# A change to a kernel

A Trainium2 kernel in raw Bass. Each change is traced through the code before it is run; then its result is given, and at the end why.

## The inputs

The reference program's inputs, by name, type and shape:

~~~text
x: float32 [3125, 256]
src: int32 [53125]
dst: int32 [53125]
edge_attr_64: float32 [53125, 64]
edge_type_16: int32 [53125]
edge_weight: float32 [53125]
L0_gnn_W1: float32 [256, 256]
L0_gnn_b1: float32 [256]
L0_gnn_W2: float32 [256, 256]
L0_gnn_b2: float32 [256]
L1_gnn_relvectors: float32 [16, 256]
L1_gnn_w_ih: float32 [768, 256]
L1_gnn_w_hh: float32 [768, 256]
L1_gnn_b_ih: float32 [768]
L1_gnn_b_hh: float32 [768]
L2_gnn_ln_g: float32 [256]
L2_gnn_ln_b: float32 [256]
L2_gnn_Wq: float32 [256, 256]
L2_gnn_bq: float32 [256]
L2_gnn_Wk: float32 [256, 256]
L2_gnn_bk: float32 [256]
L2_gnn_Wv: float32 [256, 256]
L2_gnn_bv: float32 [256]
L2_gnn_Wo: float32 [256, 256]
L2_gnn_bo: float32 [256]
L2_gnn_Wdk: float32 [256, 64]
L2_gnn_bdk: float32 [256]
L2_gnn_Wdv: float32 [256, 64]
L2_gnn_bdv: float32 [256]
L3_gnn_W: float32 [256, 256]
L3_gnn_b: float32 [256]
~~~

## The kernel

This version passes the check below. Parts that the changes do not touch are left out, as marked.

~~~python
from contextlib import ExitStack
import numpy as np
import concourse.bass as bass
import concourse.mybir as mybir
F32 = mybir.dt.float32
F16 = mybir.dt.float16
BF16 = mybir.dt.bfloat16
I32 = mybir.dt.int32
ALU = mybir.AluOpType
ACT = mybir.ActivationFunctionType
AX = mybir.AxisListType
P = 128
NODES = 3125
EDGES = 53125
D = 256
HALF = D // P
ATTR = 64
RELS = 16
NODE_TILES = -(-NODES // P)
NODES_P = NODE_TILES * P
EDGE_TILES = -(-EDGES // P)
EDGES_P = EDGE_TILES * P
NO_NODE = 4095
SEL_J = 4
SEL_P = EDGE_TILES // SEL_J
BUILD_W = 8
# ... lines 27 to 31 left out
BUILD_GROUPS = BUILD_BATCHES * BATCH_GROUPS
BUILD_STEPS = BUILD_GROUPS * BUILD_GROUP
BUILD_COLS = NODE_TILES * BUILD_W
SLOT_COLS = 256
REGION_COLS = (BUILD_GROUP + 2) * SLOT_COLS
ADJ_COLS = NODES_P + BUILD_GROUP * BUILD_W
BASE_BITS = 9
BASE_PACK = 1 << BASE_BITS
HIST_BITS = 5
HIST_PACK = 1 << HIST_BITS
EDGE_STEPS = EDGE_TILES + NODE_TILES - 1
CHUNK = 400
CHUNKS = NODES_P // CHUNK
RESTORED = 2
# ... lines 46 to 53 stand in the diff
class Chain:
    def __init__(self, engine, sem):
        self.engine, self.sem, self.n = engine, sem, 0
    def __call__(self, instruction):
        self.n += 1
        instruction.then_inc(self.sem, 1)
        self.engine.wait_ge(self.sem, self.n)
class Scope:
    def __init__(self, nc, name):
        self.nc, self.name, self.stack, self.semaphores = nc, name, ExitStack(), []
# ... lines 64 to 71 left out
    def sb(self, name, shape, dt=F32):
        return self.stack.enter_context(self.nc.sbuf_tensor(f"{self.name}_{name}", list(shape), dt))
    def ps(self, name, shape, dt=F32):
        return self.stack.enter_context(self.nc.psum_tensor(f"{self.name}_{name}", list(shape), dt))
    def sem(self, name):
        self.semaphores.append(self.nc.alloc_semaphore(name=f"{self.name}_{name}"))
        return self.semaphores[-1]
    def sems(self, name, n):
        return [self.sem(f"{name}{k}") for k in range(n)]
    def block(self):
        return self.stack.enter_context(self.nc.Block())
def prepare(nc, io, keep):
# ... lines 84 to 90 left out
    ROWS = EDGE_STEPS // SEL_J
    with Scope(nc, "prep") as sc:
# ... lines 93 to 96 left out
        wts, held_wts, angle, cut = (sc.sb(n, by_edge) for n in ("wts", "held_wts", "angle", "cut"))
# ... lines 98 to 121 left out
        rows = sc.sb("rows", [ROWS, SEL_J, P], F16)
# ... lines 123 to 135 left out
        counts = sc.sb("counts", [P, NODE_TILES * RELS])
# ... lines 137 to 139 left out
        sums = sc.ps("sums", [P, 8, 512])
        scale = PowerScale(sc, keep["x_scale"][:, :], sums[:, 3, :])
# ... lines 142 to 149 left out
        block = sc.block()
# ... lines 151 to 376 left out
        def _(pe):
# ... lines 378 to 396 left out
            for b in range(SEL_J):
                for j in range(SEL_J):
                    last = nc.tensor.matmul(sums[0:ROWS, 7, b * P:(b + 1) * P], pick_e[:, j, b * ROWS:(b + 1) * ROWS],
# ... lines 400 to 414 left out
            with pe.Fori(0, 5) as i:
                _, at = nc.values_load_multi_w_load_instructions(
# ... lines 417 to 424 left out
                for slot in range(2):
                    pe.wait_ge(hots, i * 4 + slot * 2 + 2)
                    pe.sem_inc(tick, 1)
                    for k in range(HIST_BATCH):
                        if k % HIST_GROUP == 0:
                            place_now = place_of(slot, k // HIST_GROUP)
                        last = nc.tensor.matmul(
# ... lines 432 to 434 left out
                    last.then_inc(used, 1)
            pe.wait_ge(used, 10)
            nc.tensor.matmul(hist_ps, zero[:, 0:P], zero[:, :], start=False, stop=True,
                             skip_group_check=True).then_inc(summed, 1)
            pe.wait_ge(moved_b, 2)
            scale.on_tensor(nc, pe, keep["ident"][:, :])
            pe.wait_ge(turned, 1)
            for g in range(turns):
                if g >= 2:
                    pe.wait_ge(turned_out, g - 1)
                for b in range(min(4, NODE_TILES - 4 * g)):
                    t = 4 * g + b
                    last = nc.tensor.transpose(sums[0:RELS, 1 + g % 2, b * P:(b + 1) * P],
                                               counts[:, t * RELS:(t + 1) * RELS], keep["ident"][:, :])
                last.then_inc(turned, 1)
def change_loops(nc, keep, how, looped):
    flat = keep["adj"][:, :, :].rearrange("p t d -> p (t d)")
    most = (NODE_TILES - 1) * (ADJ_COLS + P)
    blocks = flat[:, 0:most].rearrange("p (t d) -> p t d", d=ADJ_COLS + P)[:, :, 0:P]
    ones = keep["ident"][:, :].unsqueeze(1).broadcast_to([P, NODE_TILES - 1, P])
# ... lines 455 to 468 stand in the diff
                         stop=True).then_inc(self.spread, 1)
    def on_vector(self, nc, dve, own):
        dve.wait_ge(self.spread, 1)
        own(nc.vector.reduce_max(self.top[:, :], self.bank[:, 0:P], axis=AX.X))
        own(nc.vector.tensor_scalar(self.top[:, :], self.top[:, :], 2.0 ** -100, None, ALU.max))
        own(nc.vector.tensor_scalar(self.bits[:, :], self.top[:, :].bitcast(I32), 23, None, ALU.logical_shift_right))
        own(nc.vector.tensor_scalar(self.exponent[:, 0:1], self.bits[:, :], -1.0, 268.0, ALU.mult, ALU.add))
        own(nc.vector.tensor_scalar(self.exponent[:, 1:2], self.bits[:, :], 14.0, None, ALU.subtract))
        own(nc.vector.tensor_scalar(self.scales.bitcast(I32), self.exponent[:, :], 23, None, ALU.logical_shift_left))
def build_matrix(nc, io, keep):
    SLOTS = 2
    BATCHES = BUILD_BATCHES
    BODY = 4
    with Scope(nc, "build") as sc:
# ... lines 483 to 486 left out
        part = sc.ps("part", [P, 2, REGION_COLS])
        zeroed, cleared, rows_hot, cols_hot, summed, added, copied, looped, tick = (
            sc.sem(n) for n in ("zeroed", "cleared", "rows_hot", "cols_hot", "summed", "added", "copied",
                                "looped", "tick"))
        flat = part[:, :, :].rearrange("p r c -> p (r c)")
        adj = keep["adj"]
# ... lines 493 to 501 left out
        block = sc.block()
        @block.gpsimd
        def _(pool):
            nc.gpsimd.memset(zero[:, :], 0.0).then_inc(zeroed, 1)
            nc.gpsimd.memset(adj[:, :, 0:BUILD_W], 0.0).then_inc(cleared, 1)
        @block.vector
        def _(dve):
# ... lines 509 to 518 left out
            def add(n, g, columns):
# ... lines 520 to 525 left out
                at = adj[:, :, bass.ds(columns[g], BUILD_W)]
# ... lines 527 to 603 left out
def aggregate(nc, io, keep, name, source, scaled=False, relations=False, save=False, restore=False, scales=None,
              attr_peak=False, attr_split=None):
    SLOTS = 5
    with Scope(nc, name) as sc:
        grow, shrink = (NORMED_SCALE, 1.0 / NORMED_SCALE) if scales is None else (scales[:, 0:1], scales[:, 1:2])
        parts = sc.sb("parts", [P, NODE_TILES, 2, D], F16)
        raw = sc.sb("raw", [P, SLOTS, D])
        staged = sc.sb("staged", [P, HALF, CHUNK])
        ps = sc.ps("sums", [P, 2, HALF, 512])
        if relations:
            counts = sc.sb("counts", [RELS, CHUNK])
            vectors = sc.sb("vectors", [RELS, D])
# ... lines 616 to 618 left out
            attr_seen, chain_sem = sc.sem("attr_seen"), sc.sem("chain")
            attr_scale = PowerScale(sc, keep["attr_scale"][:, :], sc.ps("peak_ps", [P, 512]))
        if attr_split is not None:
            attr_raw, attr_parts = sc.sb("attr_raw", [P, SPLIT_COLS]), keep["attr_parts"]
# ... lines 623 to 625 left out
        prepared, high_done, low_done, summed, out0, out1, free, tick = (
            sc.sem(n) for n in ("prepared", "high_done", "low_done", "summed", "out0",
                                "out1", "free", "tick"))
        stored = sc.sems("stored", HALF)
        saved, restored = sc.sem("saved"), sc.sem("restored")
        block = sc.block()
        adj = keep["adj"]
        rows = source.rearrange("(t p) f -> t p f", p=P)
# ... lines 634 to 820 left out
                attr_scale.on_tensor(nc, pe, keep["ident"][:, :])
SLOTS = 5
ROUNDS = NODE_TILES // SLOTS
def each(engine, i, waits, emit, done, tick=None):
# ... lines 825 to 832 left out
        for to, source, _, _ in loads:
            sp.dma_start(to(k), source(k)).then_inc(loaded[k], 16)
    with sp.Fori(1, ROUNDS) as i:
        for to, source, free, ahead in loads:
# ... lines 837 to 841 left out
class Norm:
    def __init__(self, sc):
        self.stats = sc.sb("stats", [P, SLOTS, 6])
        self.mean_var = sc.sb("mean_var", [P, SLOTS, 2])
        self.spread = sc.sb("spread", [P, SLOTS])
        self.inverse = sc.sb("inverse", [P, SLOTS])
        self.power = sc.sb("power", [P, SLOTS])
        (self.stat_done, self.mean_done, self.spread_done, self.inverse_done, self.power_set,
         self.tick) = (sc.sem(n) for n in ("stat_done", "mean_done", "spread_done", "inverse_done", "power_set",
                                           "norm_tick"))
    def statistics(self, nc, dve, i, between=None):
        each(dve, i, [self.stat_done], lambda k: nc.vector.bn_aggr(self.mean_var[:, k, :], self.stats[:, k, :]),
             self.mean_done, self.tick)
        dve.wait_ge(self.mean_done, i * SLOTS + SLOTS)
        nc.vector.tensor_scalar(self.spread[:, :], self.mean_var[:, :, 1], LN_EPS, None,
                                ALU.add).then_inc(self.spread_done, 1)
        if between is not None:
            between()
        dve.wait_ge(self.inverse_done, i + 1)
    def on_vector(self, nc, dve, i, y, before, out, done, between=None):
        each(dve, i, [before], lambda k: nc.vector.bn_stats(self.stats[:, k, :], y(k)), self.stat_done)
        self.statistics(nc, dve, i, between)
        for k in range(SLOTS):
            nc.vector.tensor_scalar(out(k), y(k), self.mean_var[:, k, 0:1], self.inverse[:, k:k + 1], ALU.subtract,
                                    ALU.mult).then_inc(done, 1)
    def set_power(self, nc, pool):
        nc.gpsimd.memset(self.power[:, :], -0.5).then_inc(self.power_set, 1)
        pool.wait_ge(self.power_set, 1)
    def on_pool(self, nc, pool, i):
        pool.wait_ge(self.spread_done, i + 1)
        nc.gpsimd.tensor_tensor(self.inverse[:, :], self.spread[:, :], self.power[:, :],
                                ALU.pow).then_inc(self.inverse_done, 1)
def round_rows(a, i):
    return a[bass.ds(i * (SLOTS * P), SLOTS * P), :].rearrange("(k p) f -> p k f", p=P)
def finish_rounds(nc, pool, norm, stores, ready, ahead, stored, tick, norm_ahead=False):
# ... lines 877 to 883 left out
        pool.wait_ge(ready, i * SLOTS + SLOTS + ahead)
        pool.sem_inc(tick, 1)
        for dest, what in stores:
            pool.dma_start(round_rows(dest, i), what(i)).then_inc(stored, 16)
    if norm_ahead:
        pool.wait_ge(ready, ROUNDS * SLOTS + ahead)
# ... lines 890 to 895 stand in the diff
    with Scope(nc, name) as sc:
        w = sc.sb("w", [P, HALF, D])
        b = sc.sb("b", [P, D])
        agg = sc.sb("agg", [P, SLOTS, HALF, P])
        y = sc.sb("y", [P, SLOTS, D])
        result = sc.sb("result", [P, NODE_TILES, D])
        ps = sc.ps("ps", [P, SLOTS, 512])
        norm = Norm(sc) if residual is not None else None
        x = keep.get("rows_of_slots") if norm and relu else (sc.sb("x", [P, SLOTS, D]) if norm else None)
        loaded = sc.sems("loaded", SLOTS)
        consts, multiplied, biased, activated, ready, stored, tick = (
            sc.sem(n) for n in ("consts", "multiplied", "biased", "activated", "ready", "stored", "tick"))
        if scales is not None:
            peak_ps = sc.ps("peak_ps", [P, 512])
            scale = PowerScale(sc, scales, peak_ps)
            peaks = sc.sb("peaks", [P, ROUNDS])
            chain_sem, round_peak = sc.sem("chain"), sc.sem("round_peak")
        block = sc.block()
        dinv = lambda i, k: keep["dinv"][:, bass.ds(i * SLOTS + k, 1)]
# ... lines 915 to 919 left out
        def _(sp):
            sp.dma_start(w[:, :, :], weight.rearrange("(h p) n -> p h n", p=P)).then_inc(consts, 16)
            sp.dma_start(b[:, :], bias).then_inc(consts, 16)
            load_slots(sp, loads, loaded)
        @block.tensor
        def _(pe):
            pe.wait_ge(consts, 32)
            with pe.Fori(0, ROUNDS) as i:
                for k in range(SLOTS):
                    pe.wait_ge(loaded[k], i * (16 * len(loads)) + 16 * len(loads))
                    pe.sem_inc(tick, 1)
                    pe.wait_ge(biased, i * SLOTS + k + 1)
                    pe.sem_inc(tick, 1)
                    for h in range(HALF):
                        last = nc.tensor.matmul(ps[:, k, 0:D], agg[:, k, h, :], w[:, h, :], start=(h == 0),
# ... lines 935 to 937 left out
                scale.on_tensor(nc, pe, keep["ident"][:, :])
# ... lines 939 to 969 left out
        def _(pool):
            finish_rounds(nc, pool, norm, [(dest, lambda i: result[:, bass.ds(i * SLOTS, SLOTS), :])], ready, SLOTS,
                          stored, tick)
def gru_update(nc, io, keep):
    PS = 3
# ... lines 975 to 987 left out
        ps = sc.ps("ps", [P, PS, 2, 512])
        norm = Norm(sc)
        result = sc.sb("result", [P, NODE_TILES, D])
        agg_in, rows_in, x_in = sc.sems("agg_in", SLOTS), sc.sems("rows_in", SLOTS), sc.sems("x_in", SLOTS)
# ... lines 992 to 1000 left out
        bias_peak = sc.sb("bias_peak", [2, 1])
        w_scale = sc.sb("w_scale", [P, 2])
        scale = PowerScale(sc, w_scale[:, :], turned_ps[:, 0, :])
        dkv_in, scaled = sc.sem("dkv_in"), sc.sem("scaled")
        block = sc.block()
# ... lines 1006 to 1037 left out
                sp.dma_start(x_in_rows[:, k, :], tile_rows(io["x1"])(k)).then_inc(rows_in[k], 16)
                sp.dma_start(agg[:, k, :, :], agg_tiles(io)(k)).then_inc(agg_in[k], 16)
            for k in range(SLOTS):
                sp.dma_start(x[:, k, :], tile_rows(io["x1"])(k)).then_inc(x_in[k], 16)
# ... lines 1042 to 1046 left out
                                 tile_rows(io["x1"])(i * SLOTS + k)).then_inc(rows_in[k], 16)
# ... lines 1048 to 1053 left out
                    sp.dma_start(x[:, k, :], tile_rows(io["x1"])(i * SLOTS + k)).then_inc(x_in[k], 16)
        @block.tensor
        def _(pe):
            scale.on_tensor(nc, pe, keep["ident"][:, :])
            pe.wait_ge(scaled, 1)
            pe.wait_ge(consts, 64)
            def turn(i, k):
                pe.wait_ge(rows_in[k], i * 16 + 16)
                pe.sem_inc(tick, 1)
                pe.wait_ge(x_ready, i * SLOTS + k + (2 if k == 0 else 1))
                pe.sem_inc(tick, 1)
                for h in range(HALF):
                    last = nc.tensor.transpose(turned_ps[:, k % 2, h * P:(h + 1) * P], x_in_rows[:, k, h * P:(h + 1) * P],
                                               keep["ident"][:, :])
                last.then_inc(turned, 1)
# ... lines 1069 to 1159 left out
        def _(pool):
            finish_rounds(nc, pool, norm, [(io["x2"], lambda i: result[:, bass.ds(i * SLOTS, SLOTS), :])], ready, SLOTS,
                          stored, tick)
def attention_inputs(nc, io, keep):
    with Scope(nc, "qkv") as sc:
# ... lines 1165 to 1174 left out
        scale = PowerScale(sc, keep["q_scale"][:, :], turned_ps[:, 0, :])
        peaks = sc.sb("peaks", [P, ROUNDS])
        chain_sem, round_peak = sc.sem("chain"), sc.sem("round_peak")
        ps = sc.ps("ps", [P, 3, 2, 512])
        norm = Norm(sc)
        loaded, stored = sc.sems("loaded", SLOTS), sc.sem("stored")
        consts, normed, gained, shifted, turned, x_ready, multiplied, ready, tick, cleared = (
            sc.sem(n) for n in ("consts", "normed", "gained", "shifted", "turned", "x_ready", "multiplied", "ready",
                                "tick", "cleared"))
        block = sc.block()
        PS = 3
        @block.sync
        def _(sp):
            sp.dma_start(w[:, :, :], io["w_qkv"].rearrange("(h p) n -> p h n", p=P)).then_inc(consts, 16)
            sp.dma_start(b[:, :], io["b_qkv"]).then_inc(consts, 16)
            sp.dma_start(gain[:, :], io["ln_g"]).then_inc(consts, 16)
            sp.dma_start(shift[:, :], io["ln_b"]).then_inc(consts, 16)
            load_slots(sp, [(lambda k: x[:, k, :], tile_rows(io["x2"]), normed, 0)], loaded)
# ... lines 1193 to 1239 left out
            def turn(i, k):
                pe.wait_ge(shifted, i * SLOTS + k + 1)
                pe.sem_inc(tick, 1)
                pe.wait_ge(x_ready, i * SLOTS + k + (2 if k == 0 else 1))
                pe.sem_inc(tick, 1)
                for h in range(HALF):
                    last = nc.tensor.transpose(turned_ps[:, k % 2, h * P:(h + 1) * P], y[:, k, h * P:(h + 1) * P],
                                               keep["ident"][:, :])
                last.then_inc(turned, 1)
# ... lines 1249 to 1265 left out
            scale.on_tensor(nc, pe, keep["ident"][:, :])
# ... lines 1267 to 1278 left out
        def _(pool):
            nc.gpsimd.memset(keep["total"][:, :, :], 0.0).then_inc(cleared, 1)
            finish_rounds(nc, pool, norm, [(io["kv"], lambda i: result[:, bass.ds(i * SLOTS, SLOTS), :])],
                          ready, SLOTS, stored, tick, norm_ahead=True)
def attention_edges(nc, io, keep):
    G = 4
    U = 2 * G
    BODY = 50
    GROUPS = EDGE_STEPS // G
    LOOPS = -(-GROUPS // BODY)
    RING = 5
    LAST = (LOOPS - 1) * BODY
    TAIL = GROUPS - LAST
    ROUND = 2 * RING
    with Scope(nc, "edges") as outer:
        place = outer.sb("place", [P, EDGE_STEPS], F16)
        cut = outer.sb("cut", [P, EDGE_STEPS])
# ... lines 1296 to 1304 left out
            high_done, low_done, loaded = (sc.sem(n) for n in ("high_done", "low_done", "loaded"))
# ... lines 1306 to 1308 left out
            def _(sp):
                sp.dma_start(src_row[:, :], io["src_row"]).then_inc(loaded, 16)
                sp.dma_start(column[:, :], io["edge_columns"].rearrange("(o s) -> o s", o=1)).then_inc(loaded, 16)
                sp.dma_start(packed[:, :], io["edge_groups"].rearrange("(o s) -> o s", o=1)).then_inc(loaded, 16)
                sp.dma_start(place[:, :], io["edge_places"]).then_inc(loaded, 16)
                sp.dma_start(cut[:, :], io["edge_cuts"]).then_inc(loaded, 16)
                sp.dma_start(same[:, :], io["edge_same"]).then_inc(loaded, 16)
                sp.wait_ge(loaded, 96)
            @block.scalar
            def _(act):
                for at in tiles:
                    nc.scalar.activation(q_parts[:, at, 0, :], keep["q"][:, at, :], ACT.Identity,
                                         scale=keep["q_scale"][:, 0:1]).then_inc(high_done, 1)
            @block.vector
            def _(dve):
                def low(n):
                    at = tiles[n]
                    dve.wait_ge(high_done, n + 1)
                    nc.vector.scalar_tensor_tensor(q_parts[:, at, 1, :], keep["q"][:, at, :], keep["q_scale"][:, 0:1],
                                                   q_parts[:, at, 0, :], ALU.mult, ALU.subtract).then_inc(low_done, 1)
                for n in range(len(tiles)):
                    low(n)
# ... lines 1331 to 1374 left out
                def columns(first, count):
                    return nc.values_load_multi_w_load_instructions(
                        column[0:1, bass.ds(first * G, count * G)], engines=[mybir.EngineType.SP], min_val=0,
                        max_val=EDGES_P - P,
                        skip_runtime_bounds_check_because="the chip counted these tiles itself")[1]
# ... lines 1380 to 1527 left out
                def turn(g, m, value, more=True):
                    gate(g, m)
                    copy_later(g, m - 1, value)
                    mark(g, m)
                    if more:
                        activate(g, m + 1, range(G))
# ... lines 1534 to 1623 left out
def attention_update(nc, io, keep):
    with Scope(nc, "attn") as sc:
# ... lines 1626 to 1632 left out
        ps = sc.ps("ps", [P, SLOTS, 512])
        norm = Norm(sc)
        result = sc.sb("result", [P, NODE_TILES, D])
        s_in, x_in = sc.sems("s_in", SLOTS), sc.sems("x_in", SLOTS)
        stored, restored = sc.sem("stored"), sc.sem("restored")
        consts, turned, s_ready, multiplied, biased, added, ready, tick = (
            sc.sem(n) for n in ("consts", "turned", "s_ready", "multiplied", "biased", "added", "ready", "tick"))
        block = sc.block()
# ... lines 1641 to 1644 left out
                sp.dma_start(keep["adj"][:, tiles, columns], io["adj_copy"][:, tiles, columns]).then_inc(restored, 16)
# ... lines 1646 to 1648 left out
                sp.dma_start(s[:, k, :], tile_rows(io["edge_sum"])(k)).then_inc(s_in[k], 16)
                sp.dma_start(x[:, k, :], tile_rows(io["x2"])(k)).then_inc(x_in[k], 16)
# ... lines 1651 to 1654 left out
                    sp.dma_start(s[:, k, :], tile_rows(io["edge_sum"])(i * SLOTS + k)).then_inc(s_in[k], 16)
# ... lines 1656 to 1658 left out
                    sp.dma_start(x[:, k, :], tile_rows(io["x2"])(i * SLOTS + k)).then_inc(x_in[k], 16)
            sp.wait_ge(restored, 16 * (1 + NODE_TILES - SLOTS))
        @block.tensor
        def _(pe):
# ... lines 1663 to 1672 left out
            with pe.Fori(0, ROUNDS) as i:
                turn(i, 0)
                for k in range(SLOTS):
# ... lines 1676 to 1681 left out
                    for h in range(HALF):
                        last = nc.tensor.matmul(ps[:, k, 0:D], s_t[:, k, h, :], w[:, h, :], start=(h == 0), stop=(h == 1))
                    last.then_inc(multiplied, 1)
        @block.scalar
        def _(act):
            act.sem_inc(s_ready, 2)
            with act.Fori(0, ROUNDS) as i:
                for k in range(SLOTS):
                    act.wait_ge(biased, i * SLOTS + k + 1)
                    act.sem_inc(tick, 1)
                    act.wait_ge(turned, i * SLOTS + k + 1)
                    nc.scalar.activation(s_t[:, k, :, :].rearrange("p h n -> p (h n)"), turned_ps[:, k % 2, 0:D],
                                         ACT.Copy).then_inc(s_ready, 1)
        @block.vector
        def _(dve):
            dve.sem_inc(ready, SLOTS)
            dve.sem_inc(biased, SLOTS)
            dve.wait_ge(consts, 32)
            with dve.Fori(0, ROUNDS) as i:
                each(dve, i, [multiplied, ready], lambda k: nc.vector.tensor_tensor(
                    y[:, k, :], ps[:, k, 0:D], b[:, :], ALU.add), biased)
                for k in range(SLOTS):
                    dve.wait_ge(x_in[k], i * 16 + 16)
                    dve.wait_ge(biased, i * SLOTS + k + 1 + SLOTS)
# ... lines 1706 to 1710 left out
        def _(pool):
            finish_rounds(nc, pool, norm, [(io["x3"], lambda i: result[:, bass.ds(i * SLOTS, SLOTS), :])], ready, SLOTS,
                          stored, tick)
def program(nc, io):
    with Scope(nc, "all") as sc:
        keep = {
            "dinv": sc.sb("dinv", [P, NODE_TILES]),
            "ident": sc.sb("ident", [P, P]),
            "x_scale": sc.sb("x_scale", [P, 2]),
            "z_scale": sc.sb("z_scale", [P, 2]),
            "q_scale": sc.sb("q_scale", [P, 2]),
            "attr_scale": sc.sb("attr_scale", [P, 2]),
# ... lines 1723 to 1725 left out
        with Scope(nc, "first") as held:
            tables = held.sb("tables", [P, 2 * BUILD_STEPS + BUILD_COLS + BUILD_GROUPS])
            halves = tables[:, 0:BUILD_STEPS + BUILD_COLS].bitcast(F16)
            keep["rows"], keep["keys"] = halves[:, 0:BUILD_STEPS], halves[:, BUILD_STEPS:2 * BUILD_STEPS]
            keep["key_of"] = halves[:, 2 * BUILD_STEPS:]
            keep["tables"] = tables
            places = tables[0:1, BUILD_STEPS + BUILD_COLS:].bitcast(I32)
            keep["offset"] = places[:, 0:BUILD_STEPS]
# ... lines 1734 to 1750 stand in the diff
            keep["w_high"], keep["w_low"], keep["bias_parts"] = (
                held.sb(n, [P, 2 * D], F16) for n in ("w_high", "w_low", "bias_parts"))
            keep["bias_row"] = held.sb("bias_row", [P, P], F16)
            keep["d_scale"] = held.sb("d_scale", [P, 1])
            gru_update(nc, io, keep)
            attention_inputs(nc, io, keep)
# ... lines 1757 to 1762 left out
def kernel(**inputs):
# ... lines 1764 to 1785 left out
    def rows(v):
# ... lines 1787 to 1811 left out
    scratch("dst_place", [EDGE_STEPS, P], F16)
    scratch("edge_places", [P, EDGE_STEPS], F16)
    scratch("edge_cuts", [P, EDGE_STEPS])
    scratch("src_row", [P, EDGE_STEPS], I32)
    scratch("edge_columns", [EDGE_STEPS], I32)
    scratch("edge_groups", [EDGE_STEPS // 8], I32)
    scratch("edge_same", [P, EDGE_STEPS // 4])
# ... lines 1819 to 1825 stand in the diff
    program(nc, io)
    r = run_bass_kernel_spmd(nc, [arrays], core_ids=[0])
    return r.results[0]["out"][0:NODES]
~~~

## The check

Each version is built for the chip and then run in the instruction-level simulator with its race detector on. The run must end, and the outputs must be finite and agree with the reference within bounds. A version can fail by a data race, a semaphore race, a deadlock, NaN or inf, wrong values, a read of memory that it has not written, or a refusal by the build. The simulator fills memory that was never written with NaN and refuses most reads of bytes that still belong to an earlier tile. The race detector takes semaphore waits and drains, with what follows from them, as order. Queue order serves between TensorE's matmuls and transposes, except in the row-tile case below; on another engine it does not order a compute instruction's write after an earlier compute instruction's read, whatever the distance. It also counts as data races, when nothing orders them, two engines on one PSUM bank and 32-partition quadrant, reads included; two matmuls from different row tiles of one tiling mode into one bank and quadrant; and two Pool instructions in which different Q7 cores both read or both write the same 16 partitions, the cores being counted from each operand's start partition. A wait on an engine's compute instruction covers its earlier compute instructions. Most reads of SBUF or PSUM bytes last written under another tensor's name are refused, padding included.

## Change 1, to the kernel above

~~~diff
--- before.py
+++ after.py
@@ -46,8 +46,8 @@
 LN_EPS = 1e-5
 PEAK_COLS = 832
 PEAK_PIECES = EDGES_P // 2 // PEAK_COLS
-SPLIT_COLS = 832
-SPLIT_PIECES = 16
+SPLIT_COLS = 416
+SPLIT_PIECES = EDGES_P // 2 // SPLIT_COLS
 GROUP_PACK = 1 << 11
 BIAS_ROW = 32768.0
 NORMED_SCALE = 1024.0
@@ -455,14 +455,14 @@
     nc.vector.tensor_tensor(blocks, blocks, ones, how).then_inc(looped, 1)
     nc.vector.tensor_tensor(flat[:, most:most + P], flat[:, most:most + P], keep["ident"][:, :], how).then_inc(looped, 1)
 class PowerScale:
-    def __init__(self, sc, scales, bank):
+    def __init__(self, sc, scales, bank, tag=""):
         self.scales = scales
         self.bank = bank
-        self.peak = sc.sb("peak", [P, 1])
-        self.top = sc.sb("top", [P, 1])
-        self.bits = sc.sb("bits", [P, 1], I32)
-        self.exponent = sc.sb("exponent", [P, 2], I32)
-        self.peaked, self.spread = sc.sem("peaked"), sc.sem("peak_spread")
+        self.peak = sc.sb(tag + "peak", [P, 1])
+        self.top = sc.sb(tag + "top", [P, 1])
+        self.bits = sc.sb(tag + "bits", [P, 1], I32)
+        self.exponent = sc.sb(tag + "exponent", [P, 2], I32)
+        self.peaked, self.spread = sc.sem(tag + "peaked"), sc.sem(tag + "peak_spread")
     def on_tensor(self, nc, pe, ident):
         pe.wait_ge(self.peaked, 1)
         nc.tensor.matmul(self.bank[:, 0:P], self.peak[:, :].broadcast_to([P, P]), ident, start=True,
@@ -890,6 +890,384 @@
         for dest, what in stores:
             pool.dma_start(round_rows(dest, ROUNDS - 1), what(ROUNDS - 1)).then_inc(stored, 16)
     pool.wait_ge(stored, 16 * len(stores) * ROUNDS)
+CHAIN_TILES = (4, 4, 4, 4, 4, 3, 2)
+CHAIN_FIRST = tuple(sum(CHAIN_TILES[:c]) for c in range(len(CHAIN_TILES)))
+CHAIN_ORDERS = ((0, 1, 2, 3, 4, 5, 6), (1, 0, 2, 3, 4, 5, 6), (0, 2, 1, 3, 4, 5, 6))
+CHAIN_WIDTH = 4 * P
+PEAKS_AT = (6, 6, 6, 6, 4, 4, 0)
+SPLITS_AT = (5, 5, 5, 5, 5, 4, 3)
+def layers(nc, io, keep):
+    CHUNKS_IN = len(CHAIN_TILES)
+    PASSES = len(CHAIN_ORDERS)
+    STEPS = [(p, c) for p in range(PASSES) for c in CHAIN_ORDERS[p]]
+    TURN = 4
+    with Scope(nc, "layers") as sc:
+        held = sc.sb("held", [P, NODE_TILES, D])
+        staged = sc.sb("staged", [P, HALF, CHAIN_WIDTH])
+        y = sc.sb("y", [P, 4, D])
+        w = [sc.sb(f"w{p}", [P, HALF, D]) for p in range(2)]
+        b = [sc.sb(f"b{p}", [P, D]) for p in range(2)]
+        dz = sc.sb("dz", [P, NODE_TILES])
+        stats = sc.sb("stats", [P, 4, 6])
+        mean_var = sc.sb("mean_var", [P, 4, 2])
+        spread = sc.sb("spread", [P, 4])
+        inverse = sc.sb("inverse", [P, 4])
+        power = sc.sb("power", [P, 4])
+        bias_peak = sc.sb("bias_peak", [P, 1])
+        sums = sc.ps("sums", [P, 2, HALF, CHAIN_WIDTH])
+        turned = sc.ps("turned", [P, 4, 512])
+        attr_scale = PowerScale(sc, keep["attr_scale"][:, :], turned[:, 3, :])
+        with_bound = PowerScale(sc, keep["z_scale"][:, :], turned[:, 3, :], "bound_")
+        attr_raw, attr_parts = keep["attr_raw"], keep["attr_parts"]
+        adj = keep["adj"]
+        spare = held[:, :, :].bitcast(F16)
+        counts = w[0][0:RELS, :, :].rearrange("p h f -> p (h f)")
+        vectors = b[0][0:RELS, :]
+        x_in, x_stored, saved, back0, back1, consts = (sc.sem(n) for n in (
+            "x_in", "x_stored", "saved", "back0", "back1", "consts"))
+        x_rows = sc.sems("x_rows", ROUNDS)
+        (prepared, high_done, low_done, summed, out0, out1, biased, activated, multiplied, stat_done, mean_done,
+         spread_done, inverse_done, power_set, normed, looped, chain_sem, tick) = (sc.sem(n) for n in (
+             "prepared", "high_done", "low_done", "summed", "out0", "out1", "biased", "activated", "multiplied",
+             "stat_done", "mean_done", "spread_done", "inverse_done", "power_set", "normed", "looped", "chain", "tick"))
+        peak_in, split_in, split_stored = sc.sems("peak_in", 2), sc.sems("split_in", 2), sc.sems("split_stored", 2)
+        attr_seen, attr_scaled, rounded, rest = (sc.sem(n) for n in ("attr_seen", "attr_scaled", "rounded", "rest"))
+        rel_in, vec_in, scaled_vec = (sc.sem(n) for n in ("rel_in", "vec_in", "scaled_vec"))
+        sum_stored = sc.sems("sum_stored", HALF)
+        block = sc.block()
+        def tiles_of(c):
+            return range(CHAIN_FIRST[c], CHAIN_FIRST[c] + CHAIN_TILES[c])
+        def width(c):
+            return CHAIN_TILES[c] * P
+        def columns(c):
+            return slice(CHAIN_FIRST[c] * P, CHAIN_FIRST[c] * P + width(c))
+        def made(g):
+            return sum(CHAIN_TILES[c] for _, c in STEPS[:g])
+        def made_at(p, t):
+            order = [s for c in CHAIN_ORDERS[p] for s in tiles_of(c)]
+            return NODE_TILES * (p + 1) + order.index(t) + 1
+        def matrix(p, c, s):
+            if p > 0 and c == 0:
+                return spare[:, s, 0:width(c)]
+            if p == 2 and c == 1:
+                return adj[:, s, 0:width(c)]
+            return adj[:, s, columns(c)]
+        def parts(p, s):
+            return spare[:, s, :] if p == 0 else adj[:, s, (p - 1) * CHAIN_WIDTH:p * CHAIN_WIDTH]
+        def loops_done(c):
+            order = [d for d in CHAIN_ORDERS[1] if d != 1] + [1]
+            return sum(CHAIN_TILES[d] for d in order[:order.index(c) + 1])
+        def shrink(p):
+            return (keep["x_scale"][:, 1:2], keep["z_scale"][:, 1:2], 1.0 / NORMED_SCALE)[p]
+        def split_before(p, j):
+            return (p - 1) * sum(SPLITS_AT) + sum(SPLITS_AT[:j])
+        @block.sync
+        def _(sp):
+            def load_piece(n):
+                sp.dma_start(attr_raw[:, n % 2, :], io["attr_t"][:, n * SPLIT_COLS:(n + 1) * SPLIT_COLS]).then_inc(
+                    split_in[n % 2], 16)
+            def split_pieces(p, j):
+                for n in range(split_before(p, j), split_before(p, j) + SPLITS_AT[j]):
+                    sp.wait_ge(rest, n + 1)
+                    sp.sem_inc(tick, 1)
+                    if n + 2 < SPLIT_PIECES:
+                        load_piece(n + 2)
+                    for half in range(2):
+                        at = half * (EDGES_P // 2) + n * SPLIT_COLS
+                        sp.dma_start(
+                            io["attr_parts"].rearrange("(a f) e -> f a e", a=2)[:, :, at:at + SPLIT_COLS],
+                            attr_parts[half * ATTR:(half + 1) * ATTR, n % 2, :, :]).then_inc(split_stored[n % 2], 16)
+            def save(c):
+                sp.dma_start(io["adj_copy"][:, :, columns(c)], adj[:, :, columns(c)]).then_inc(saved, 16)
+            for n in range(ROUNDS):
+                rows = slice(n * SLOTS * P, (n + 1) * SLOTS * P)
+                sp.dma_start(held[:, n * SLOTS:(n + 1) * SLOTS, :],
+                             io["x"][rows, :].rearrange("(t p) f -> p t f", p=P)).then_inc(x_rows[n], 16)
+            for p in range(2):
+                sp.dma_start(w[p][:, :, :], io[f"w{p + 1}"].rearrange("(h p) n -> p h n", p=P)).then_inc(consts, 16)
+                sp.dma_start(b[p][:, :], io[f"b{p + 1}"]).then_inc(consts, 16)
+            save(0)
+            for c in range(1, CHUNKS_IN):
+                sp.wait_ge(saved, 16 * c)
+                sp.sem_inc(tick, 1)
+                save(c)
+            sp.wait_ge(saved, 16 * CHUNKS_IN)
+            sp.sem_inc(tick, 1)
+            sp.wait_ge(summed, CHUNKS_IN)
+            sp.sem_inc(tick, 1)
+            sp.dma_start(spare[:, :, :], io["adj_copy"][:, :, columns(0)]).then_inc(back0, 16)
+            sp.wait_ge(attr_scaled, 1)
+            sp.sem_inc(tick, 1)
+            load_piece(0)
+            load_piece(1)
+            for j in range(CHUNKS_IN):
+                split_pieces(1, j)
+            sp.wait_ge(multiplied, NODE_TILES)
+            sp.sem_inc(tick, 1)
+            sp.dma_start(vectors, io["relvectors"]).then_inc(vec_in, 16)
+            for j, c in enumerate(CHAIN_ORDERS[2]):
+                g = 2 * CHUNKS_IN + j
+                sp.wait_ge(summed, g)
+                sp.sem_inc(tick, 1)
+                if j == 0:
+                    sp.dma_start(adj[:, :, 0:CHAIN_WIDTH], io["adj_copy"][:, :, columns(1)]).then_inc(back1, 16)
+                sp.dma_start(counts[:, 0:width(c)], io["rel_counts"][:, columns(c)]).then_inc(rel_in, 16)
+                for h, out in enumerate((out0, out1)):
+                    sp.wait_ge(out, g + 1)
+                    sp.sem_inc(tick, 1)
+                    sp.dma_start(io["agg_t"][h, :, columns(c)], staged[:, h, 0:width(c)]).then_inc(sum_stored[h], 16)
+                split_pieces(2, j)
+            for h in range(HALF):
+                sp.wait_ge(sum_stored[h], 16 * CHUNKS_IN)
+                sp.sem_inc(tick, 1)
+            for r in range(2):
+                sp.wait_ge(split_stored[r], 16 * SPLIT_PIECES)
+                sp.sem_inc(tick, 1)
+        @block.gpsimd
+        def _(pool):
+            nc.gpsimd.memset(power[:, :], -0.5).then_inc(power_set, 1)
+            for piece in range(PEAK_PIECES):
+                if piece >= 2:
+                    pool.wait_ge(attr_seen, piece - 1)
+                    pool.sem_inc(tick, 1)
+                pool.dma_start(keep["attr_slots"][:, piece % 2, :],
+                               io["attr_t"][:, piece * PEAK_COLS:(piece + 1) * PEAK_COLS]).then_inc(
+                                   peak_in[piece % 2], 16)
+            pool.wait_ge(power_set, 1)
+            pool.sem_inc(tick, 1)
+            for j, c in enumerate(CHAIN_ORDERS[1]):
+                rows = columns(c)
+                n = CHAIN_TILES[c]
+                g = CHUNKS_IN + j
+                pool.wait_ge(low_done, NODE_TILES + made(g))
+                pool.sem_inc(tick, 1)
+                if j:
+                    pool.wait_ge(x_stored, 16 * j)
+                    pool.sem_inc(tick, 1)
+                pool.dma_start(y[:, 0:n, :], io["x"][rows, :].rearrange("(t p) f -> p t f", p=P)).then_inc(x_in, 16)
+                pool.wait_ge(spread_done, j + 1)
+                nc.gpsimd.tensor_tensor(inverse[:, 0:n], spread[:, 0:n], power[:, 0:n], ALU.pow).then_inc(inverse_done, 1)
+                pool.wait_ge(normed, made(g + 1) - NODE_TILES)
+                pool.sem_inc(tick, 1)
+                pool.dma_start(io["x1"][rows, :].rearrange("(t p) f -> p t f", p=P), y[:, 0:n, :]).then_inc(x_stored, 16)
+            pool.wait_ge(x_stored, 16 * CHUNKS_IN)
+        @block.tensor
+        def _(pe):
+            def turn(g):
+                p, c = STEPS[g]
+                pe.wait_ge(out0, g + 1)
+                pe.sem_inc(tick, 1)
+                pe.wait_ge(out1, g + 1)
+                pe.sem_inc(tick, 1)
+                if made(g):
+                    pe.wait_ge(activated, made(g))
+                    pe.sem_inc(tick, 1)
+                for k in range(CHAIN_TILES[c]):
+                    for h in range(HALF):
+                        last = nc.tensor.matmul(turned[:, k, 0:D], staged[:, h, k * P:(k + 1) * P], w[p][:, h, :],
+                                                start=(h == 0), stop=(h == HALF - 1))
+                    last.then_inc(multiplied, 1)
+            pe.wait_ge(consts, 64)
+            pe.sem_inc(tick, 1)
+            for g, (p, c) in enumerate(STEPS):
+                j = g % CHUNKS_IN
+                if g >= 2:
+                    pe.wait_ge(out0, g - 1)
+                    pe.sem_inc(tick, 1)
+                    pe.wait_ge(out1, g - 1)
+                    pe.sem_inc(tick, 1)
+                if p > 0 and c == 0:
+                    pe.wait_ge(back0, 16)
+                    pe.sem_inc(tick, 1)
+                if p == 2:
+                    pe.wait_ge(looped, loops_done(c))
+                    pe.sem_inc(tick, 1)
+                for s in range(NODE_TILES):
+                    if j == 0:
+                        pe.wait_ge(low_done, s + 1 if p == 0 else made_at(p - 1, s))
+                        pe.sem_inc(tick, 1)
+                    for h in range(HALF):
+                        for part in range(2):
+                            last = nc.tensor.matmul(
+                                sums[:, g % 2, h, 0:width(c)],
+                                parts(p, s)[:, part * D + h * P:part * D + (h + 1) * P], matrix(p, c, s),
+                                start=(s == 0 and part == 0),
+                                stop=(s == NODE_TILES - 1 and part == 1 and p < 2))
+                    if s == TURN and 0 < g <= 2 * CHUNKS_IN:
+                        turn(g - 1)
+                    if s == 3 * TURN and g == 0:
+                        with_bound.on_tensor(nc, pe, keep["ident"][:, :])
+                    if s == 3 * TURN and g == CHUNKS_IN:
+                        attr_scale.on_tensor(nc, pe, keep["ident"][:, :])
+                if p == 2:
+                    pe.wait_ge(scaled_vec, 1)
+                    pe.sem_inc(tick, 1)
+                    pe.wait_ge(rel_in, 16 * j + 16)
+                    pe.sem_inc(tick, 1)
+                    for h in range(HALF):
+                        last = nc.tensor.matmul(sums[:, g % 2, h, 0:width(c)], vectors[:, h * P:(h + 1) * P],
+                                                counts[:, 0:width(c)], start=False, stop=True)
+                last.then_inc(summed, 1)
+        @block.scalar
+        def _(act):
+            def round_tile(p, t, temp):
+                nc.scalar.activation(parts(p, t)[:, 0:D], temp, ACT.Identity,
+                                     scale=NORMED_SCALE if p == 2 else 1.0).then_inc(high_done, 1)
+            for t in range(NODE_TILES):
+                act.wait_ge(prepared, t + 1)
+                act.sem_inc(tick, 1)
+                round_tile(0, t, y[:, t % 4, :])
+            for g, (p, c) in enumerate(STEPS):
+                j = g % CHUNKS_IN
+                if p < 2 or j == 0:
+                    if g:
+                        act.wait_ge(multiplied, made(g))
+                        act.sem_inc(tick, 1)
+                else:
+                    act.wait_ge(sum_stored[0], 16 * j)
+                    act.sem_inc(tick, 1)
+                act.wait_ge(summed, g + 1)
+                nc.scalar.activation(staged[:, 0, 0:width(c)], sums[:, g % 2, 0, 0:width(c)], ACT.Identity,
+                                     scale=shrink(p)).then_inc(out0, 1)
+                if p < 2:
+                    if j == 0:
+                        act.wait_ge(saved, 16 * CHUNKS_IN if p else 16)
+                        act.sem_inc(tick, 1)
+                    for k, t in enumerate(tiles_of(c)):
+                        act.wait_ge((activated, normed)[p], made(g) - p * NODE_TILES + k + 1)
+                        act.sem_inc(tick, 1)
+                        round_tile(p + 1, t, y[:, k, :])
+                if p:
+                    for n in range(split_before(p, j), split_before(p, j) + SPLITS_AT[j]):
+                        if n >= 2:
+                            act.wait_ge(split_stored[n % 2], 32 * (n // 2))
+                            act.sem_inc(tick, 1)
+                        act.wait_ge(split_in[n % 2], 16 * (n // 2) + 16)
+                        act.sem_inc(tick, 1)
+                        nc.scalar.activation(attr_parts[:, n % 2, 0, :], attr_raw[:, n % 2, :], ACT.Identity,
+                                             scale=keep["attr_scale"][:, 0:1]).then_inc(rounded, 1)
+        @block.vector
+        def _(dve):
+            own = Chain(dve, chain_sem)
+            def rest_of_tile(p, t, temp, scale):
+                if scale is None:
+                    nc.vector.tensor_tensor(parts(p, t)[:, D:2 * D], temp, parts(p, t)[:, 0:D],
+                                            ALU.subtract).then_inc(low_done, 1)
+                else:
+                    nc.vector.scalar_tensor_tensor(parts(p, t)[:, D:2 * D], temp, scale, parts(p, t)[:, 0:D], ALU.mult,
+                                                   ALU.subtract).then_inc(low_done, 1)
+            def first_parts(tiles):
+                for t in tiles:
+                    dve.wait_ge(x_rows[t // SLOTS], 16)
+                    if t >= 4:
+                        dve.wait_ge(low_done, t - 3)
+                    nc.vector.tensor_scalar(y[:, t % 4, :], held[:, t, :], keep["dinv"][:, t:t + 1],
+                                            keep["x_scale"][:, 0:1], ALU.mult, ALU.mult).then_inc(prepared, 1)
+                for t in tiles:
+                    dve.wait_ge(high_done, t + 1)
+                    rest_of_tile(0, t, y[:, t % 4, :], None)
+            def bound():
+                dve.wait_ge(consts, 64)
+                own(nc.vector.tensor_reduce(with_bound.peak[:, :], w[0][:, :, :], AX.XY, ALU.max,
+                                            apply_absolute_value=True))
+                own(nc.vector.tensor_reduce(bias_peak[:, :], b[0][:, :], AX.X, ALU.max, apply_absolute_value=True))
+                own(nc.vector.tensor_scalar(with_bound.peak[:, :], with_bound.peak[:, :], keep["x_scale"][:, 1:2],
+                                            D * 32768.0, ALU.mult, ALU.mult))
+                own(nc.vector.tensor_tensor(with_bound.peak[:, :], with_bound.peak[:, :], bias_peak[:, :], ALU.add))
+                nc.vector.nop().then_inc(with_bound.peaked, 1)
+                with_bound.on_vector(nc, dve, own)
+                own(nc.vector.tensor_scalar(dz[:, :], keep["dinv"][:, :], keep["z_scale"][:, 0:1], None, ALU.mult))
+            def peaks(j):
+                first = sum(PEAKS_AT[:j])
+                for piece in range(first, first + PEAKS_AT[j]):
+                    dve.wait_ge(peak_in[piece % 2], 16 * (piece // 2) + 16)
+                    nc.vector.tensor_reduce(keep["attr_peaks"][:, piece:piece + 1],
+                                            keep["attr_slots"][:, piece % 2, :], AX.X, ALU.max,
+                                            apply_absolute_value=True).then_inc(attr_seen, 1)
+                if first + PEAKS_AT[j] == PEAK_PIECES and PEAKS_AT[j]:
+                    dve.wait_ge(attr_seen, PEAK_PIECES)
+                    own(nc.vector.reduce_max(attr_scale.peak[:, :], keep["attr_peaks"], axis=AX.X))
+                    nc.vector.nop().then_inc(attr_scale.peaked, 1)
+            def without_loops(p, c):
+                for t in tiles_of(c):
+                    at = (t - CHAIN_FIRST[c]) * P
+                    ones = matrix(p, c, t)[:, at:at + P]
+                    nc.vector.tensor_tensor(ones, ones, keep["ident"][:, :], ALU.subtract).then_inc(looped, 1)
+            def finish(g):
+                p, c = STEPS[g]
+                n = made(g)
+                for k, t in enumerate(tiles_of(c)):
+                    dve.wait_ge(multiplied, n + k + 1)
+                    if p == 0:
+                        if n + k >= 4:
+                            dve.wait_ge(low_done, NODE_TILES + n)
+                        else:
+                            dve.wait_ge(low_done, NODE_TILES)
+                    to = y[:, k, :] if p == 0 else turned[:, k, 0:D]
+                    nc.vector.scalar_tensor_tensor(to, turned[:, k, 0:D], keep["dinv"][:, t:t + 1], b[p][:, :], ALU.mult,
+                                                   ALU.add).then_inc(biased, 1)
+                if p:
+                    dve.wait_ge(x_in, 16 * (g - CHUNKS_IN) + 16)
+                for k, t in enumerate(tiles_of(c)):
+                    dve.wait_ge(biased, n + k + 1)
+                    if p == 0:
+                        nc.vector.tensor_scalar(y[:, k, :], y[:, k, :], 0.0, dz[:, t:t + 1], ALU.max,
+                                                ALU.mult).then_inc(activated, 1)
+                    else:
+                        nc.vector.scalar_tensor_tensor(y[:, k, :], turned[:, k, 0:D], 0.0, y[:, k, :], ALU.max,
+                                                       ALU.add).then_inc(activated, 1)
+                if p:
+                    n = made(g) - NODE_TILES
+                    tiles = CHAIN_TILES[c]
+                    for k in range(tiles):
+                        dve.wait_ge(activated, NODE_TILES + n + k + 1)
+                        nc.vector.bn_stats(stats[:, k, :], y[:, k, :]).then_inc(stat_done, 1)
+                    for k in range(tiles):
+                        dve.wait_ge(stat_done, n + k + 1)
+                        nc.vector.bn_aggr(mean_var[:, k, :], stats[:, k, :]).then_inc(mean_done, 1)
+                    dve.wait_ge(mean_done, n + tiles)
+                    nc.vector.tensor_scalar(spread[:, 0:tiles], mean_var[:, 0:tiles, 1], LN_EPS, None,
+                                            ALU.add).then_inc(spread_done, 1)
+                    dve.wait_ge(inverse_done, g - CHUNKS_IN + 1)
+                    for k in range(tiles):
+                        nc.vector.tensor_scalar(y[:, k, :], y[:, k, :], mean_var[:, k, 0:1], inverse[:, k:k + 1],
+                                                ALU.subtract, ALU.mult).then_inc(normed, 1)
+                for k, t in enumerate(tiles_of(c)):
+                    dve.wait_ge(high_done, NODE_TILES + made(g) + k + 1)
+                    rest_of_tile(p + 1, t, y[:, k, :], NORMED_SCALE if p else None)
+            for first in range(0, NODE_TILES, 4):
+                first_parts(range(first, min(first + 4, NODE_TILES)))
+            bound()
+            for g, (p, c) in enumerate(STEPS):
+                j = g % CHUNKS_IN
+                if p < 2 or j == 0:
+                    if g:
+                        dve.wait_ge(multiplied, made(g))
+                else:
+                    dve.wait_ge(sum_stored[1], 16 * j)
+                dve.wait_ge(summed, g + 1)
+                nc.vector.tensor_scalar(staged[:, 1, 0:width(c)], sums[:, g % 2, 1, 0:width(c)], shrink(p), None,
+                                        ALU.mult).then_inc(out1, 1)
+                if p == 1 and c != 1:
+                    without_loops(1, c)
+                if p < 2:
+                    finish(g)
+                if p == 0:
+                    peaks(j)
+                    if j == CHUNKS_IN - 1:
+                        attr_scale.on_vector(nc, dve, own)
+                        nc.vector.nop().then_inc(attr_scaled, 1)
+                else:
+                    for n in range(split_before(p, j), split_before(p, j) + SPLITS_AT[j]):
+                        dve.wait_ge(rounded, n + 1)
+                        nc.vector.scalar_tensor_tensor(
+                            attr_parts[:, n % 2, 1, :], attr_raw[:, n % 2, :], keep["attr_scale"][:, 0:1],
+                            attr_parts[:, n % 2, 0, :], ALU.mult, ALU.subtract).then_inc(rest, 1)
+                if p == 2 and j == 0:
+                    dve.wait_ge(back1, 16)
+                    without_loops(2, 1)
+                    dve.wait_ge(vec_in, 16)
+                    nc.vector.tensor_scalar(vectors, vectors, NORMED_SCALE, None, ALU.mult).then_inc(scaled_vec, 1)
 def agg_tiles(io):
     return lambda t: io["agg_t"][:, :, bass.ds(t * P, P)].rearrange("h p n -> p h n")
 def gcn_update(nc, io, keep, name, weight, bias, dest, residual=None, relu=True, scales=None):
@@ -1734,17 +2112,12 @@
             keep["base"] = places[:, BUILD_STEPS:BUILD_STEPS + BUILD_GROUPS // 2]
             keep["attr_slots"] = tables[:, 0:2 * PEAK_COLS].rearrange("p (s e) -> p s e", s=2)
             keep["attr_parts"] = tables[:, 0:2 * SPLIT_COLS].bitcast(F16).rearrange("p (s a e) -> p s a e", a=2, s=2)
+            keep["attr_raw"] = tables[:, 2 * SPLIT_COLS:4 * SPLIT_COLS].rearrange("p (s e) -> p s e", s=2)
             keep["attr_peaks"] = tables[:, 2 * PEAK_COLS:2 * PEAK_COLS + PEAK_PIECES]
-            keep["rows_of_slots"] = tables[:, 0:SLOTS * D].rearrange("p (k f) -> p k f", f=D)
             prepare(nc, io, keep)
             keep["adj"] = held.sb("adj", [P, NODE_TILES, ADJ_COLS], F16)
             build_matrix(nc, io, keep)
-            aggregate(nc, io, keep, "agg0", io["x"], scaled=True, save=True, scales=keep["x_scale"],
-                      attr_peak=True)
-            gcn_update(nc, io, keep, "gcn0", io["w1"], io["b1"], io["z1"], scales=keep["z_scale"][:, :])
-            aggregate(nc, io, keep, "agg1", io["z1"], scales=keep["z_scale"], attr_split=0)
-            gcn_update(nc, io, keep, "gcn1", io["w2"], io["b2"], io["x1"], residual=io["x"])
-            aggregate(nc, io, keep, "agg2", io["x1"], relations=True, attr_split=1)
+            layers(nc, io, keep)
         with Scope(nc, "third") as held:
             keep["q"] = held.sb("q", [P, NODE_TILES, D])
             keep["total"] = held.sb("total", [P, NODE_TILES + 3, D])
@@ -1819,7 +2192,7 @@
     scratch("attr_parts", [2 * ATTR, EDGES_P], F16)
     scratch("adj_copy", [P, NODE_TILES, NODES_P], F16)
     scratch("agg_t", [HALF, P, NODES_P])
-    for name in ("z1", "x1", "x2", "x3", "edge_sum"):
+    for name in ("x1", "x2", "x3", "edge_sum"):
         scratch(name, [NODES_P, D])
     scratch("kv", [NODES_P, 2 * D])
     scratch("out", [NODES_P, D], kind="ExternalOutput")
~~~

### Trace

1. The hunks, in order.
- `SPLIT_COLS` becomes 416 and `SPLIT_PIECES` becomes 26624 // 416 = 64.
- `PowerScale` takes a `tag` that prefixes its tile and semaphore names.
- The new `layers` has one block with five engine programs, 21 steps (3 passes × 7 chunks), PSUM `sums` and `turned`, SBUF `held` (seen as `spare`), `staged`, `y`, `w`, `b`, and about 40 semaphores.
- `program` adds the `keep["attr_raw"]` view, drops `rows_of_slots`, and replaces five calls by `layers`.
- Scratch `z1` is dropped.

2. Constants. NODE_TILES = 25 and EDGES_P = 416·128 = 53248. `CHAIN_TILES` sums to 25, `PEAKS_AT` to 32 = PEAK_PIECES, and `SPLITS_AT` to 32, which twice gives 64. `attr_parts` takes words 0..831 of `tables` and `attr_raw` takes 832..1663, so the two are disjoint inside the old `attr_slots` range. These close.

3. Space. PSUM: `sums` is 2·2·2 KiB = 8 KiB and `turned` is 4·2 KiB, so all eight banks are used and none is exceeded. SBUF: `held` 25600, `staged` 4096, `y` 4096, `w` 4096, `b` 2048 and small tiles come to roughly 40.3 KB. The printed tiles of the old relation `aggregate` are 25600 + 5120 + 3200 + 1600 + 1024 + 3328 = 39872 bytes. The growth is a few hundred bytes, and the full total has left-out terms.

4. Could a chunk of `adj` be overwritten before it is saved? Pass 1 parts go to `adj[:, s, 0:512]`. ScalarE waits `saved` 16 at g = 0, and only `save(0)` is outstanding then, because `sp.wait_ge(saved, 16 * c)` precedes each later save. Pass 2 parts go to columns 512:1024 and begin at g = 7, behind `saved` 112 and `summed` 8, when chunk 1 has been read. VectorE's halves follow `high_done`. No fault here.

5. Is `held` safe as `spare`? VectorE reads `held[:, t, :]` before `prepared`, and ScalarE writes the same bytes after it. The `back0` reload waits `summed` 7, so every pass 0 read has ended. `y[:, t % 4, :]` is reused behind `low_done` t − 3. Ordered.

6. Bank `turned[:, 3]` is shared by both `PowerScale` objects and `turn`. `with_bound.on_tensor` runs at g = 0, s = 12. `turn(0)` waits `out1` 1, which VectorE gives after `bound()` has ended through its own chain. `attr_scale.on_tensor` runs at g = 7, s = 12, after `turn(6)`; the last four-tile chunk before it is chunk 4, whose reads `turn(5)` already waited for through `activated`. VectorE waits for `spread` inside iteration g = 6, and of `low_done` PE at g = 7 needs only tiles 0..12 to get there. Neither a conflict nor a cycle.

7. Passes 0 and 1, progress. At g = 7 PE reaches s = 4 with low_done 30 and issues `turn(6)`. `finish(6)` then supplies tiles 23 and 24 (low_done 49, 50) before s = 23. At g = 14 PE waits through `made_at(1, s)`, and `turn(13)` is issued at s = 4, so `finish(13)` can bring low_done to 75. `back0` is issued before SP waits `attr_scaled`. Split pieces of pass 1 need `rest` up to 32, which VectorE gives during g = 7..13. Steps 0..13 complete.

8. `vectors` is `b[0][0:RELS, :]`. SP waits only `multiplied` 25 before loading it; can VectorE still be reading `b[0]` in `finish(6)`? SP has already passed `pe`-independent waits `rest` 1..32, all incremented by VectorE after that read. Covered.

9. Pass 2, first step, g = 14, c = 0, on PE. After s = 24 the matmuls do not increment anything. PE then runs `pe.wait_ge(scaled_vec, 1)`, waits `rel_in` 16, issues the two `vectors` matmuls, and only then `last.then_inc(summed, 1)` raises `summed` from 14 to 15.

10. Who increments `scaled_vec`? Only VectorE: `nc.vector.tensor_scalar(vectors, vectors, NORMED_SCALE, None, ALU.mult).then_inc(scaled_vec, 1)`, under `if p == 2 and j == 0:`. That branch stands at the end of the body of `for g, (p, c) in enumerate(STEPS)`. In the same iteration, g = 14, VectorE first executes `dve.wait_ge(multiplied, 50)`, which passes, and then `dve.wait_ge(summed, g + 1)`, which is `summed` ≥ 15.

11. Could an earlier iteration reach the branch? For g = 0..13 p is 0 or 1, so no. Could `summed` reach 15 another way? Its only increment is PE's, once per step, and steps 0..13 give exactly 14. VectorE's queue is strict FIFO according to the Trainium skill's TensorE page, and the wait is on its own program, so the scaling cannot pass it. PE waits for VectorE's scaling and VectorE waits for PE's sum.

12. Do other engines break the cycle? ScalarE at g = 14 also waits `summed` 15. SP passes `summed` 14, issues `back1` and `rel_in`, then waits `out0` 15, which ScalarE would give. Pool ends after seven stores. All remaining waits hang from `summed` 15, so none supplies the missing increment.

13. Weighing. The orders traced in passes 0 and 1 close, and no new operand was seen to be illegal. The mutual wait `scaled_vec` 1 against `summed` 15 is met on every schedule at the first step of pass 2. The forecast is a hang there, ahead of any value comparison.

Verdict before the run: it deadlocks (chance of passing: 2 in 100).

### Result

The version deadlocked.

~~~text
DeadlockException: Deadlock detected!
simulate(): machine quiescent with 17 timeline(s) still parked — deadlock:
  core 0 I-2547: parked on SemWait { wait: SyncWait { sync_type: semaphore, id: 119, ant_name: Some("layers_out0"), wait_mode: sem_ge_imm, wait_value: Some(15), wait_reg: None }, receive_overhead_ns: 0 }
  core 0 I-4837: parked on SemWait { wait: SyncWait { sync_type: semaphore, id: 145, ant_name: Some("layers_scaled_vec"), wait_mode: sem_ge_imm, wait_value: Some(1), wait_reg: None }, receive_overhead_ns: 12 }
  core 0 I-5958: parked on SemWait { wait: SyncWait { sync_type: semaphore, id: 118, ant_name: Some("layers_summed"), wait_mode: sem_ge_imm, wait_value: Some(15), wait_reg: None }, receive_overhead_ns: 8 }
  core 0 I-6979: parked on SemWait { wait: SyncWait { sync_type: semaphore, id: 118, ant_name: Some("layers_summed"), wait_mode: sem_ge_imm, wait_value: Some(15), wait_reg: None }, receive_overhead_ns: 7 }
[cut]
~~~

## Trying a fix

Steps 9 to 11 found it. The message's wait on `layers_scaled_vec` for 1 is PE's, and the two on `layers_summed` for 15 fit VectorE and ScalarE; `layers_out0` for 15 is SP's. The scaling must precede VectorE's wait for `summed` 15.

~~~diff
--- before.py
+++ after.py
@@ -1246,4 +1246,7 @@
                 else:
                     dve.wait_ge(sum_stored[1], 16 * j)
+                if p == 2 and j == 0:
+                    dve.wait_ge(vec_in, 16)
+                    nc.vector.tensor_scalar(vectors, vectors, NORMED_SCALE, None, ALU.mult).then_inc(scaled_vec, 1)
                 dve.wait_ge(summed, g + 1)
                 nc.vector.tensor_scalar(staged[:, 1, 0:width(c)], sums[:, g % 2, 1, 0:width(c)], shrink(p), None,
@@ -1267,6 +1270,4 @@
                     dve.wait_ge(back1, 16)
                     without_loops(2, 1)
-                    dve.wait_ge(vec_in, 16)
-                    nc.vector.tensor_scalar(vectors, vectors, NORMED_SCALE, None, ALU.mult).then_inc(scaled_vec, 1)
 def agg_tiles(io):
     return lambda t: io["agg_t"][:, :, bass.ds(t * P, P)].rearrange("h p n -> p h n")
~~~

SP loads `vectors` after `rest` 32, which VectorE gives at g = 13, so the earlier wait for `vec_in` needs nothing from step 14 behind PE's wait for `scaled_vec`. PE then gets `scaled_vec`, and `summed` reaches 15. `back1` stays later, and the chunk that needs it comes at g = 16. No space is added. Pass 2 runs for the first time, so a race or wrong value hidden by the hang remains the main risk, though its split, store and `looped` counts close. Chance of passing: 80 in 100.

The patched version passed the check.

The run confirms that every step, pass 2 included, now ends with sound outputs and no race in the simulator; the patched version was not run on a chip. The patch cures the fault by moving the scaling with its increment and its wait for `vec_in` ahead of the wait for `summed` 15, and adds no new wait. VectorE's copy for step 14 now stands behind `dve.wait_ge(vec_in, 16)` and the scaling.

## Why change 1 failed

A wait cannot be met by an increment that itself lies behind that wait; the rule comes from the code. Before the change no `scaled_vec` of this fused loop existed: the relation sum was a separate `aggregate` call. A chip would hang too (not run); the Trainium skill's page on debugging hangs lists an unsatisfiable set of semaphore waits as a cause.

The trace in hindsight. The forecast was right, and by the real cause; steps 9 to 11 decided it.

Step 8 is false in its words "`pe`-independent waits `rest` 1..32": VectorE gives those increments after `summed` 8 to 14, which PE raises. Its conclusion still holds, since the increments follow `finish(6)`, the last read of `b[0]` as a bias. Step 1's "about 40 semaphores" is low: `layers` allocates 48, the four of the two `PowerScale` objects included. Nothing rests on that count.

The parked `summed` 15 waits support step 7's claim that steps 0 to 13 complete. The patched version keeps the lines of steps 4 to 6 and passes with the race detector on. Step 3 left the space total open because of left-out lines, and the patched version, which adds no tile, shows that the tiles fit.

To carry over. When a fused, software-pipelined loop gives a one-time preparation to another engine, check that, in the program of the engine that gives it, its increment stands ahead of every wait that only the consuming step's progress past that preparation can meet; an increment at the end of that same step's iteration can close a cycle.
